# A change to a kernel

A Trainium2 kernel in raw Bass. Each change is traced through the code before it is run; then its result is given, and at the end why.

## The inputs

From the reference program:

~~~python
kernel_name = 'mk_prb_d1_jaxref_r4_2107a5'
_drawn_inputs = setup_inputs
def setup_inputs(seed: int=0):
    np.random.seed(seed)
    _w = jnp.asarray
    def _L0_attn_setup():
        import jax, jax.numpy as jnp
        import numpy as np
        DIM = 256
        HEADS = 16
        HEAD_DIM = DIM // HEADS
        DECAY = 0.95
        EPS = 1e-05
        def _decay_mask(S, dtype):
            idx = jnp.arange(S)
            diff = (idx[:, None] - idx[None, :]).astype(jnp.float32)
            mask = jnp.where(diff >= 0, jnp.exp(diff * np.log(DECAY)), 0.0)
            return mask.astype(dtype)
        key = jax.random.key(seed)
        ks = jax.random.split(key, 11)
        B, S, D = (2, 512, DIM)
        s = 1.0 / np.sqrt(D)
        inp = {'x': jax.random.normal(ks[0], (B, S, D), dtype=jnp.float32), 'Wq': jax.random.normal(ks[1], (D, D), dtype=jnp.float32) * s, 'bq': jnp.zeros((D,), jnp.float32), 'Wk': jax.random.normal(ks[2], (D, D), dtype=jnp.float32) * s, 'bk': jnp.zeros((D,), jnp.float32), 'Wv': jax.random.normal(ks[3], (D, D), dtype=jnp.float32) * s, 'bv': jnp.zeros((D,), jnp.float32), 'Wo': jax.random.normal(ks[4], (D, D), dtype=jnp.float32) * s, 'bo': jnp.zeros((D,), jnp.float32), 'gamma': jnp.ones((D,), jnp.float32), 'beta': jnp.zeros((D,), jnp.float32)}
        return inp
    _L0_attn_in = _L0_attn_setup()
    def _L0_ffn_setup():
        import jax, jax.numpy as jnp
        import numpy as np
        NUM_EXPERTS = 8
        EXPERT_CAPACITY = 2.0
        key = jax.random.key(seed)
        k1, k2, k3, k4 = jax.random.split(key, 4)
        B, T, C, H, E = (4, 1024, 256, 1024, NUM_EXPERTS)
        x = jax.random.normal(k1, (B, T, C), jnp.float32)
        gate_w = jax.random.normal(k2, (C, E), jnp.float32) * 0.02
        w1 = jax.random.normal(k3, (E, C, H), jnp.float32) * 0.02
        w2 = jax.random.normal(k4, (E, H, C), jnp.float32) * 0.02
        return {'x': x, 'gate_w': gate_w, 'w1': w1, 'w2': w2}
    _L0_ffn_in = _L0_ffn_setup()
    _d = {'L0_attn_x': _L0_attn_in['x'], 'L0_attn_Wq': _L0_attn_in['Wq'], 'L0_attn_bq': _L0_attn_in['bq'], 'L0_attn_Wk': _L0_attn_in['Wk'], 'L0_attn_bk': _L0_attn_in['bk'], 'L0_attn_Wv': _L0_attn_in['Wv'], 'L0_attn_bv': _L0_attn_in['bv'], 'L0_attn_Wo': _L0_attn_in['Wo'], 'L0_attn_bo': _L0_attn_in['bo'], 'L0_attn_gamma': _L0_attn_in['gamma'], 'L0_attn_beta': _L0_attn_in['beta'], 'L0_ffn_gate_w': _L0_ffn_in['gate_w'], 'L0_ffn_w1': _L0_ffn_in['w1'], 'L0_ffn_w2': _L0_ffn_in['w2']}
    _x0 = _d['L0_attn_x']
    _d['L0_attn_x'] = jax.random.normal(jax.random.fold_in(jax.random.key(seed), 1), (32, 512, 256), dtype=_x0.dtype)
    del _x0
    return _d
def setup_inputs(seed=0):
    import zlib
    import numpy as np
    out = dict(_drawn_inputs(seed))
    spreads = {'L0_attn_bq': (0.0, 0.1),
     'L0_attn_bk': (0.0, 0.1),
     'L0_attn_bv': (0.0, 0.1),
     'L0_attn_bo': (0.0, 0.8),
     'L0_attn_gamma': (1.0, 0.2),
     'L0_attn_beta': (0.0, 0.1)}
    factors = {'L0_ffn_gate_w': 3.37, 'L0_ffn_w1': 2.975, 'L0_ffn_w2': 2.904}
    for name, (base, spread) in spreads.items():
        noise = np.random.default_rng([zlib.crc32(name.encode()), seed]).standard_normal(out[name].shape)
        drawn = base * np.exp(spread * noise) if base else spread * noise
        out[name] = jnp.asarray(drawn.astype(out[name].dtype))
    for name, factor in factors.items():
        out[name] = (out[name] * factor).astype(out[name].dtype)
    return out
~~~

## The kernel

This version passes the check below. Parts that the changes do not touch are left out, as marked.

~~~python
from contextlib import ExitStack
import concourse.bass as bass
from concourse import mybir
F32 = mybir.dt.float32
F32R = mybir.dt.float32r
I32 = mybir.dt.int32
U32 = mybir.dt.uint32
ALU = mybir.AluOpType
ACT = mybir.ActivationFunctionType
AX = mybir.AxisListType
P = 128
B, S, D = 32, 512, 256
HEADS, HD = 16, 16
E, FF = 8, 1024
CAP = 2 * S // E
DH = D // P
TT = S // P
FT = FF // P
PAIRS = P // (2 * HD)
DECAY = 0.95
EPS = 1e-5
MAGIC = 1597463007.0
NEWTON = 3
# ... lines 24 to 55 stand in the diff
    LOG2E = 1.4426950408889634
    LN2_HI, LN2_LO = 0.693359375, -2.12194440054690581e-4
    ROUND = 12582912.0
    COEF = [1 / 5040, 1 / 720, 1 / 120, 1 / 24, 1 / 6, 0.5, 1.0, 1.0]
    STEPS = 19
# ... lines 61 to 63 left out
    def __init__(self, ctx, nc, cst):
        def sb(name, shape, dt=F32):
            return ctx.enter_context(nc.sbuf_tensor(name, shape, dt))
        def sem(name):
            return ctx.enter_context(nc.semaphore(name))
        self.cst = cst
# ... lines 70 to 72 left out
        self.rows = [sb("rows0", [P, S]), sb("rows1", [P, S])]
# ... lines 74 to 80 left out
        self.soft = sem("softmax_step")
# ... lines 82 to 137 left out
    def take_rows(self, dve, g, bank):
        dve.wait_ge(self.rows_mm, g + 1)
        dve.tensor_copy(self.rows[0][:], bank[:]).then_inc(self.rows_ready, 1)
    def top_eight(self, dve, g, k, par):
        wait_apart(dve, self.rows_ready, g + 1, self.passed)
        wait_apart(dve, self.replaced, self.ROUNDS * g + k, self.passed)
        wait_apart(dve, self.kept, 2 * (self.ROUNDS * g + k), self.passed)
        dve.max(self.best[:], self.rows[par][:]).then_inc(self.max_ready, 1)
    def their_index(self, dve, g, k, par):
        wait_apart(dve, self.max_ready, self.ROUNDS * g + k + 1, self.passed)
        dve.max_index(self.besti[:], self.best[:], self.rows[par][:]).then_inc(self.index_ready, 1)
    def strike(self, dve, g, k, par):
        dve.match_replace(self.rows[1 - par][:], self.best[:], self.rows[par][:],
                          -1.0).then_inc(self.replaced, 1)
        col = bass.ds(8 * k, 8)
        if g:
            dve.wait_ge(self.top_mm, g)
        dve.tensor_copy(self.top[:, col], self.best[:]).then_inc(self.kept, 1)
        wait_apart(dve, self.index_ready, self.ROUNDS * g + k + 1, self.passed)
        dve.tensor_copy(self.topi[:, col], self.besti[:]).then_inc(self.kept, 1)
    def whole_round(self, dve, g, k):
        self.top_eight(dve, g, k, k % 2)
        self.their_index(dve, g, k, k % 2)
        self.strike(dve, g, k, k % 2)
    def as_float(self, dve, g):
        dve.wait_ge(self.kept, 2 * self.ROUNDS * (g + 1))
        dve.tensor_copy(self.topf, self.topi[:]).then_inc(self.top_float, 1)
        dve.wait_ge(self.top_float, g + 1)
        dve.tensor_scalar(self.topf, self.topf, self.cst[:, C_OFF + g:C_OFF + g + 1], None,
                          ALU.add).then_inc(self.top_ready, 1)
# ... lines 168 to 176 left out
def attention_block(nc, x, xn_d, out, wq, wk, wv, wo, gw, w1, bvr, cst_d, vec_d, cst, vec,
                    route, s1, w_in, res, out_stored):
    with ExitStack() as ctx:
        def sb(name, shape, dt=F32):
            return ctx.enter_context(nc.sbuf_tensor(name, shape, dt))
        def sem(name):
            return ctx.enter_context(nc.semaphore(name))
        VG = D + 2 * E
# ... lines 185 to 188 left out
        w_hi = [None if i == 2 else sb(f"w_hi{i}", [P, DH, D], F32R) for i in range(4)]
        w_lo = [sb(f"w_lo{i}", [P, DH, D], F32R) for i in range(4)]
        vg_hi = sb("vg_hi", [P, DH, VG], F32R)
        xb = [sb(f"x{i}", [P, TT, D]) for i in range(2)]
        xn = sb("xn", [P, TT, D])
        vraw = sb("v_unbiased", [P, TT, VG])
        st = sb("ln_stats", [P, TT, 6])
        mv = sb("ln_mv", [P, TT, 2])
        ln_ve, ln_r, ln_a, ln_m = (sb(f"ln_{n}", [P, TT]) for n in ("ve", "r", "a", "m"))
        x_hi = sb("x_hi", [P, DH, S], F32R)
        x_lo = sb("x_lo", [P, DH, S], F32R)
        q32 = sb("q32", [P, DH, S])
        qm = [sb(f"q_parity{i}", [P, DH, 2, S]) for i in range(2)]
        qd = [sb(f"q_decayed{i}", [P, DH, S]) for i in range(2)]
# ... lines 203 to 209 stand in the diff
        o32 = sb("o32", [P, DH, S])
        ost = sb("o_stats", [P, DH, 6])
        gm = sb("g_moments", [P, DH, 2])
        gs = sb("g_means", [P, DH, 2])
        gn_ve, gn_r, gn_a, gn_m, gn_s, gn_b = (sb(f"gn_{n}", [P, DH]) for n in ("ve", "r", "a", "m", "s", "b"))
# ... lines 215 to 221 stand in the diff
        w_hi_act = sem("w_hi_by_act")
        w_hi_pool = sem("w_hi_by_pool")
# ... lines 224 to 226 left out
        ln_st = sem("ln_st")
        ln_mv = sem("ln_mv_ready")
        ln_chain = sem("ln_chain")
# ... lines 230 to 235 left out
        q32_ready = sem("q32_ready")
        k32_ready = sem("k32_ready")
        qm_ready = sem("qm_ready")
        qd_ready = sem("qd_ready")
        v_mm = sem("v_mm")
        v_out = sem("v_bank_read")
        vm_ready = sem("vm_ready")
        scored = sem("scored")
        kt_ready = sem("kt_ready")
        kn_ready = sem("kn_ready")
        t_mm = sem("t_mm")
        tm_ready = sem("tm_ready")
        s_mm = sem("s_mm")
        s_ready = sem("s_ready")
        av_done = sem("av_done")
# ... lines 251 to 253 left out
        o_ready = sem("o_ready")
        ost_ready = sem("ost_ready")
        omv_ready = sem("omv_ready")
# ... lines 257 to 263 stand in the diff
        res_in = sem("res_in")
        res_ready = sem("res_ready")
# ... lines 266 to 272 stand in the diff
        def heads(buf, t):
            return buf[:, t, :].rearrange("p (a x) -> p a x", a=2)
        x_v = x.rearrange("b (t p) c -> b p t c", p=P)
# ... lines 276 to 298 stand in the diff
            sp.dma_start(xb[0][:], x_v[0]).then_inc(x_in[0], 16)
            sp.dma_start(cst[:], cst_d).then_inc(consts_in, 16)
            sp.dma_start(vec[:], vec_d).then_inc(consts_in, 16)
            sp.dma_start(bv[:], bvr).then_inc(consts_in, 16)
# ... lines 303 to 305 left out
            sp.dma_start(xb[1][:], x_v[1]).then_inc(x_in[1], 16)
            sp.wait_ge(w_split, 5)
            sp.dma_start(s1[:], w1[0].rearrange("(h p) f -> p h f", p=P)).then_inc(w_in, 16)
            def one(b, par):
                if has(b - 2):
# ... lines 311 to 324 stand in the diff
        @block.gpsimd
        def _(pool):
# ... lines 327 to 366 stand in the diff
                f, fp, a = b + 1, 1 - par, b - 1
# ... lines 368 to 402 stand in the diff
            def query_by_parity(f, fp, h):
                act.wait_ge(q32_ready, 2 * f + h + 1)
                act.activation(qm[fp][:, h, 0, :], q32[:, h, :], ACT.Copy, scale=parity(0))
                act.activation(qm[fp][:, h, 1, :], q32[:, h, :], ACT.Copy,
                               scale=parity(1)).then_inc(qm_ready, 1)
# ... lines 408 to 411 left out
            def key_natural(f, h):
                act.wait_ge(t_mm, f)
                act.wait_ge(kt_ready, 2 * f + h + 1)
                for m in (2 * h, 2 * h + 1):
# ... lines 416 to 422 stand in the diff
            def projected(a, h):
                act.wait_ge(yt_mm, 2 * a)
                act.wait_ge(wo_mm, 2 * a + h + 1)
                act.activation(o32[:, h, :], fb[h][:], ACT.Identity,
                               bias=vec[:, V_BO + h:V_BO + h + 1]).then_inc(o_ready, 1)
            def norm(l, par, t):
                if t == 0:
                    act.wait_ge(ln_chain, LS * l + LS)
                    act.wait_ge(xn_stored, 16 * l)
                    act.wait_ge(xnt_ready, 2 * l)
                act.activation(xn[:, t, :], xb[par][:, t, :], ACT.Identity, scale=ln_r[:, t:t + 1],
                               bias=ln_m[:, t:t + 1]).then_inc(xn_ready, 1)
            def x_high(l, h):
                act.wait_ge(v_mm, TT * l)
# ... lines 437 to 443 stand in the diff
                f, fp, a, l = b + 1, 1 - par, b - 1, b + 2
                if has(a):
                    for s in range(2):
                        attn_high(a, s)
                if has(f):
                    for h in range(DH):
                        query(f, h)
# ... lines 451 to 494 stand in the diff
                dve.wait_ge(consts_in, 16 * 8)
                for i in range(4):
# ... lines 497 to 500 left out
                    hi = vg_hi[:, :, 0:D] if i == 2 else w_hi[i][:]
                    dve.tensor_tensor(w_lo[i][:], wst[:, i], hi.bitcast(F32), ALU.subtract).then_inc(w_split, 1)
                dve.wait_ge(w_hi_pool, 2)
                dve.tensor_tensor(vg_hi[:, :, D + E:], gst_w[:], vg_hi[:, :, D:D + E].bitcast(F32),
                                  ALU.subtract).then_inc(w_split, 1)
# ... lines 506 to 512 stand in the diff
                                  mask.unsqueeze(1).broadcast_to([P, 16, SUB]), ALU.mult).then_inc(s_ready, 1)
            def a_split(a, s):
                dve.wait_ge(ahi_ready, 2 * a + s + 1)
                dve.tensor_tensor(a_lo[:].rearrange("p h (c u i) -> p h c u i", u=2, i=SUB)[:, :, :, s, :],
                                  ob[:, s, :].rearrange("p (h c i) -> p h c i", h=DH, i=SUB),
                                  a_hi[:].rearrange("p h (c u i) -> p h c u i", u=2, i=SUB)[:, :, :, s, :]
                                  .bitcast(F32), ALU.subtract).then_inc(alo_ready, 1)
            def x_split(l, h):
                dve.wait_ge(xhi_ready, 2 * l + h + 1)
# ... lines 522 to 540 stand in the diff
                for h in range(DH):
                    dve.scalar_tensor_tensor(gm[:, h, 1:2], gm[:, h, 0:1], gm[:, h, 0:1], gm[:, h, 1:2],
                                             ALU.mult, ALU.add).then_inc(gm_ready, 1)
            def group_means(a):
                dve.wait_ge(gst_mm, a + 1)
                dve.tensor_copy(gs[:].rearrange("p h s -> p (h s)"), sbk[:, 3, 0:2 * DH]).then_inc(gs_ready, 1)
            def residual(a, j):
                dve.wait_ge(res_in, 16 * a + 16)
                dve.wait_ge(yt_mm, 2 * a + j + 1)
# ... lines 550 to 619 stand in the diff
            def product(dst, terms):
                for i, (w, m) in enumerate(terms):
                    last = pe.matmul(dst, w, m, start=i == 0, stop=i == len(terms) - 1)
                return last
            def three(hi, lo, mhi, mlo):
                return [(hi, mhi), (hi, mlo), (lo, mhi)]
            def turn_x(b, l, h):
                pe.wait_ge(xn_ready, TT * l + TT)
                if has(l - 1):
                    pe.wait_ge(kn_ready, TT * (l - 1) + 2 * h + 2)
                for t in range(TT):
                    last = pe.transpose(fb[h][:, t * P:(t + 1) * P], xn[:, t, h * P:(h + 1) * P], ident)
# ... lines 632 to 638 stand in the diff
                if j < 2:
                    if has(b - 2):
                        pe.wait_ge(res_ready, 2 * b - 4 + j + 1)
                else:
                    pe.wait_ge(q32_ready, 2 * f + h + 1)
# ... lines 644 to 674 left out
            def turn_keys(f, fp, h):
                if h == 0:
                    pe.wait_ge(k32_ready, 2 * f + 2)
                pe.wait_ge(v_out, TT * f + h + 3)
                for m in (2 * h, 2 * h + 1):
                    for g in range(DH):
                        at = (m - 2 * h) * D + g * P
                        last = pe.transpose(fb[h][:, at:at + P], k32[fp][:, g, m * P:(m + 1) * P], ident)
                last.then_inc(kt_ready, 1)
            def scores(b, par, z):
                if z == 0:
                    pe.wait_ge(s_ready, 4 * b)
                    pe.wait_ge(k32_ready, 2 * b + 2)
                    pe.wait_ge(tm_ready, b + 1)
                    pe.wait_ge(qm_ready, 2 * b + 2)
# ... lines 690 to 696 stand in the diff
                    for h in range(DH):
                        for s in range(2):
                            toks = slice(c * P + s * SUB, c * P + (s + 1) * SUB)
                            for p in range(PAIRS):
                                rows = slice(32 * p, 32 * p + 32)
                                at = (c - 2 * z) * 256 + h * P
# ... lines 703 to 747 stand in the diff
                            n = NSUB - 2 - 2 * m
                            at = (PAIRS * h + p) * 32
# ... lines 750 to 755 stand in the diff
                            at = (PAIRS * h + p) * 32
                            last = pe.matmul(bank[32 * p:32 * p + 32, 2 * m, h, :], kn[0:SUB, m, at:at + 32],
                                             own(slice(0, SUB), m, h, p), start=False, stop=m == TT - 1,
                                             skip_group_check=True)
                last.then_inc(t_mm, 1)
# ... lines 761 to 766 left out
            def turn_y(b, a, j):
# ... lines 768 to 772 left out
                else:
                    pe.wait_ge(o_ready, 2 * a + j + 1)
                for t in range(2):
                    for h in range(DH):
                        last = pe.transpose(fb[j][:, t * D + h * P:t * D + (h + 1) * P],
                                            o32[:, h, (2 * j + t) * P:(2 * j + t + 1) * P], ident)
# ... lines 779 to 819 stand in the diff
            return ctx.enter_context(nc.sbuf_tensor(name, shape, dt))
        def ps(name):
            return ctx.enter_context(nc.psum_tensor(name, [P, 512], F32))
        def sem(name):
            return ctx.enter_context(nc.semaphore(name))
# ... lines 825 to 840 left out
        passed = sem("pool_waits_passed")
# ... lines 842 to 845 left out
        dve_passed = sem("dve_waits_passed")
        route.passed = dve_passed
# ... lines 848 to 858 left out
        y_ready = sem("y_ready")
# ... lines 860 to 863 left out
        out_rows = out.rearrange("b s c -> (b s) c")
# ... lines 865 to 881 left out
            def one(e, par, first, last):
                if not last:
                    if first:
                        sp.wait_ge(first_lo, 4)
                    else:
                        sp.wait_ge(w_lo, PIECES * e)
                    load(e + 1)
            experts(sp, one)
        @block.gpsimd
        def _(pool):
            W = DH * FF // PIECES
# ... lines 893 to 1083 left out
def build(nc, x, wq, wk, wv, wo, gw, w1, w2, bvr, cst_d, vec_d, out):
    xn_d = nc.dram_tensor("xn_rows", [B * S, D], F32).ap()
    with ExitStack() as ctx:
        cst = ctx.enter_context(nc.sbuf_tensor("cst", [P, C_N], F32))
        vec = ctx.enter_context(nc.sbuf_tensor("vec", [P, V_N], F32))
        route = Routing(ctx, nc, cst)
# ... lines 1090 to 1092 left out
        out_stored = ctx.enter_context(nc.semaphore("out_stored"))
# ... lines 1094 to 1096 left out
def constants():
    import numpy as np
    i = np.arange(P)
    c = np.zeros((P, C_N), np.float32)
    c[:, C_ID:C_ID + P] = np.eye(P)
    d = (np.arange(SUB)[None, :] - (i % SUB)[:, None]).astype(np.float64)
# ... lines 1103 to 1109 stand in the diff
    for m in range(TT):
        c[:, C_KD + m] = np.exp((S / 2.0 - P * m - i) * np.log(DECAY))
# ... lines 1112 to 1134 left out
~~~

## The check

Each version is built for the chip and then run in the instruction-level simulator with its race detector on. The run must end, and the outputs must be finite and agree with the reference within bounds. A version can fail by a data race, a semaphore race, a deadlock, NaN or inf, wrong values, a read of memory that it has not written, or a refusal by the build. The simulator fills memory that was never written with NaN and refuses most reads of bytes that still belong to an earlier tile.

## Change 1, to the kernel above

~~~diff
--- before.py
+++ after.py
@@ -24,32 +24,30 @@
 SUB = P // 2
 NSUB = S // SUB
 SOFTMAX_SPLIT = 10
-RS = 2 + 4 * NEWTON
+RS = 1 + 3 * NEWTON
 LS = RS + 2
+GS = RS + 5
 GRP = 4
 NG = B // GRP
 BE = B * E
 C_ID, C_MASK, C_G, C_BD, C_QD, C_PAR, C_KD, C_OFF, C_N = \
-    0, 128, 192, 320, 448, 960, 962, 966, 968
+    0, 128, 192, 320, 352, 864, 866, 870, 872
 V_BQ, V_BK, V_BO, V_GA, V_BE, V_N = 0, 2, 4, 6, 8, 10
 def wait_apart(eng, sem, value, passed):
     eng.wait_ge(sem, value)
     if not isinstance(value, int):
         eng.sem_inc(passed, 1)
-def rsqrt_steps(eng, var, ve, r, a, chain, base, passed):
-    k = 0
+def rsqrt_steps(eng, ve, r, a, chain, base):
     def step(ins):
-        nonlocal k
-        k += 1
+        nonlocal base
+        base += 1
         ins.then_inc(chain, 1)
-        wait_apart(eng, chain, base + k, passed)
-    step(eng.tensor_scalar(ve, var, EPS, None, ALU.add))
+        eng.wait_ge(chain, base)
     step(eng.tensor_scalar(r.bitcast(I32), ve.bitcast(I32), -0.5, MAGIC, ALU.mult, ALU.add))
     for _ in range(NEWTON):
         step(eng.tensor_tensor(a, r, r, ALU.mult))
-        step(eng.tensor_tensor(a, a, ve, ALU.mult))
-        step(eng.tensor_scalar(a, a, -0.5, 1.5, ALU.mult, ALU.add))
-        step(eng.tensor_tensor(r, r, a, ALU.mult))
+        step(eng.scalar_tensor_tensor(a, a, -0.5, ve, ALU.mult, ALU.mult))
+        step(eng.scalar_tensor_tensor(r, a, 1.5, r, ALU.add, ALU.mult))
 class Routing:
     GB = P // E
     ROUNDS = CAP // 8
@@ -203,7 +201,7 @@
         k32 = [sb(f"k{i}", [P, DH, S]) for i in range(2)]
         kn = sb("k_natural", [P, TT, D])
         vm = [sb(f"v_parity{i}", [P, TT, VW]) for i in range(2)]
-        tm = [sb(f"state{i}", [P, NSUB - 1, DH, P]) for i in range(2)]
+        tm = [sb(f"state{i}", [P, NSUB - 1, DH, 2 * HD]) for i in range(2)]
         s_sb = [sb(f"s_sb{i}", [P, PAIRS, 512]) for i in range(2)]
         a_hi = sb("a_hi", [P, DH, S], F32R)
         a_lo = sb("a_lo", [P, DH, S], F32R)
@@ -215,7 +213,6 @@
         fb = [ctx.enter_context(nc.psum_tensor(f"front{i}", [P, 512], F32)) for i in range(2)]
         sbk = ctx.enter_context(nc.psum_tensor("scores", [P, PAIRS, 512], F32))
         ob = ctx.enter_context(nc.psum_tensor("attn", [P, 2, 512], F32))
-        pool_passed = sem("pool_passed")
         dve_passed = sem("dve_passed")
         route.passed = dve_passed
         consts_in = sem("consts_in")
@@ -257,7 +254,6 @@
         gm_ready = sem("gm_ready")
         gst_mm = sem("gst_mm")
         gs_ready = sem("gs_ready")
-        gn_chain = sem("gn_chain")
         gn_ready = sem("gn_ready")
         y_ready = sem("y_ready")
         yt_mm = sem("yt_mm")
@@ -266,7 +262,7 @@
         ident = cst[:, C_ID:C_ID + P]
         mask = cst[:, C_MASK:C_MASK + SUB]
         gones = cst[:, C_G:C_G + P]
-        bdm = cst[:, C_BD:C_BD + P]
+        bdm = cst[:, C_BD:C_BD + 2 * HD]
         qdec = cst[:, C_QD:C_QD + S]
         def parity(a):
             return cst[:, C_PAR + a:C_PAR + a + 1]
@@ -276,23 +272,11 @@
         xn_v = xn_d.rearrange("(b t p) c -> b p t c", p=P, t=TT)
         out_v = out.rearrange("b (t p) c -> b p t c", p=P)
         MID = Routing.GB
-        def passes(eng, one):
-            for b in range(-2, 2):
-                one(b, b % 2)
-            with eng.Fori(1, MID // 2) as i:
-                one(2 * i, 0)
-                one(2 * i + 1, 1)
-            one(MID, 0)
-            one(MID + 1, 1)
-            with eng.Fori(MID // 2 + 1, B // 2 - 2) as i:
-                one(2 * i, 0)
-                one(2 * i + 1, 1)
-            for b in range(B - 4, B + 1):
+        def passes(one):
+            for b in range(-2, B + 1):
                 one(b, b % 2)
         def has(b):
-            return not isinstance(b, int) or 0 <= b < B
-        def least(value):
-            return max(value, 0) if isinstance(value, int) else value
+            return 0 <= b < B
         block = ctx.enter_context(nc.Block())
         @block.sync
         def _(sp):
@@ -311,14 +295,14 @@
                     sp.wait_ge(res_ready, 2 * b - 2)
                     sp.dma_start(out_v[b - 2], res[:]).then_inc(out_stored, 16)
                 if has(b - 1):
-                    sp.wait_ge(out_stored, least(16 * b - 16))
+                    sp.wait_ge(out_stored, max(16 * b - 16, 0))
                     sp.dma_start(res[:], x_v[b - 1]).then_inc(res_in, 16)
                 if has(b + 2):
                     sp.wait_ge(xn_ready, TT * b + 3 * TT)
                     sp.dma_start(xn_v[b + 2], xn[:]).then_inc(xn_stored, 16)
                     if has(b + 4):
                         sp.dma_start(xb[par][:], x_v[b + 4]).then_inc(x_in[par], 16)
-            passes(sp, one)
+            passes(one)
             sp.wait_ge(res_ready, 2 * B)
             sp.dma_start(out_v[B - 1], res[:]).then_inc(out_stored, 16)
             sp.wait_ge(xn_stored, 16 * B)
@@ -327,40 +311,41 @@
             for i in range(2):
                 pool.memset(vm[i][:], 0.0).then_inc(vm_zero, 1)
             def ln_factor(l):
-                wait_apart(pool, ln_mv, TT * l + TT, pool_passed)
-                pool.tensor_scalar(ln_m[:], mv[:, :, 0], -1.0, None, ALU.mult).then_inc(ln_chain, 1)
-                rsqrt_steps(pool, mv[:, :, 1], ln_ve[:], ln_r[:], ln_a[:], ln_chain, LS * l + 1,
-                            pool_passed)
-                pool.tensor_tensor(ln_m[:], ln_m[:], ln_r[:], ALU.mult).then_inc(ln_chain, 1)
+                pool.wait_ge(ln_mv, TT * l + TT)
+                pool.tensor_scalar(ln_ve[:], mv[:, :, 1], EPS, None, ALU.add).then_inc(ln_chain, 1)
+                pool.wait_ge(ln_chain, LS * l + 1)
+                rsqrt_steps(pool, ln_ve[:], ln_r[:], ln_a[:], ln_chain, LS * l + 1)
+                pool.scalar_tensor_tensor(ln_m[:], mv[:, :, 0], -1.0, ln_r[:], ALU.mult,
+                                          ALU.mult).then_inc(ln_chain, 1)
             def group_factor(a):
-                wait_apart(pool, gs_ready, a + 1, pool_passed)
-                n = 0
+                n = GS * a
                 def step(ins):
                     nonlocal n
                     n += 1
                     ins.then_inc(gn_ready, 1)
-                    wait_apart(pool, gn_ready, 5 * a + n, pool_passed)
+                    pool.wait_ge(gn_ready, n)
+                pool.wait_ge(gs_ready, a + 1)
                 step(pool.tensor_tensor(gn_m[:], gs[:, :, 0], gs[:, :, 0], ALU.mult))
-                step(pool.tensor_tensor(gn_m[:], gs[:, :, 1], gn_m[:], ALU.subtract))
-                rsqrt_steps(pool, gn_m[:], gn_ve[:], gn_r[:], gn_a[:], gn_chain, RS * a,
-                            pool_passed)
-                wait_apart(pool, y_ready, 2 * a, pool_passed)
+                step(pool.scalar_tensor_tensor(gn_ve[:], gs[:, :, 1], EPS, gn_m[:], ALU.add, ALU.subtract))
+                rsqrt_steps(pool, gn_ve[:], gn_r[:], gn_a[:], gn_ready, n)
+                n += RS
+                pool.wait_ge(y_ready, 2 * a)
                 step(pool.tensor_tensor(gn_s[:], gn_r[:], vec[:, V_GA:V_GA + DH], ALU.mult))
                 step(pool.tensor_tensor(gn_m[:], gs[:, :, 0], gn_s[:], ALU.mult))
                 step(pool.tensor_tensor(gn_b[:], vec[:, V_BE:V_BE + DH], gn_m[:], ALU.subtract))
             def decayed(f, fp, h):
-                wait_apart(pool, av_done, least(2 * f - 2), pool_passed)
-                wait_apart(pool, q32_ready, 2 * f + h + 1, pool_passed)
+                pool.wait_ge(av_done, max(TT * f - TT, 0))
+                pool.wait_ge(q32_ready, 2 * f + h + 1)
                 pool.tensor_tensor(qd[fp][:, h, :], q32[:, h, :], qdec, ALU.mult).then_inc(qd_ready, 1)
             def biased(f, fp, t):
-                wait_apart(pool, av_done, least(2 * f - 2), pool_passed)
-                wait_apart(pool, v_out, TT * f + t + 1, pool_passed)
+                pool.wait_ge(av_done, max(TT * f - TT, 0))
+                pool.wait_ge(v_out, TT * f + t + 1)
                 def spread(ap):
                     return ap.rearrange("p (r a d) -> p r a d", a=2, d=HD)
                 own = heads(vm[fp], t)[:, :, 0:D].rearrange("p a (r z) -> p r a z", z=2 * HD)[:, :, :, 0:HD]
                 pool.tensor_tensor(own, spread(vraw[:, t, 0:D]), spread(bv[:]), ALU.add).then_inc(vm_ready, 1)
             def gates(f):
-                wait_apart(pool, v_out, TT * f + TT, pool_passed)
+                pool.wait_ge(v_out, TT * f + TT)
                 pool.tensor_tensor(route.score[:, :, bass.ds(f * E, E)], vraw[:, :, D:D + E],
                                    vraw[:, :, D + E:], ALU.add).then_inc(scored, 1)
             def one(b, par):
@@ -368,35 +353,39 @@
                 if has(b + 2):
                     ln_factor(b + 2)
                 if has(f):
-                    decayed(f, fp, 0)
-                    if isinstance(f, int) and f < 2:
+                    if f < 2:
                         pool.wait_ge(vm_zero, 2)
-                    for t in range(TT):
-                        biased(f, fp, t)
+                    biased(f, fp, 0)
+                    biased(f, fp, 1)
                 if has(a):
                     group_factor(a)
                 if has(f):
-                    decayed(f, fp, 1)
+                    biased(f, fp, 2)
+                    biased(f, fp, 3)
                     gates(f)
+                    for h in range(DH):
+                        decayed(f, fp, h)
             def first(b, par):
                 one(b, par)
-                if isinstance(b, int) and b == -2:
+                if b == -2:
                     pool.wait_ge(consts_in, 16 * 8)
                     pool.tensor_copy(w_hi[3][:], wst[:, 3]).then_inc(w_hi_pool, 1)
                     pool.tensor_copy(vg_hi[:, :, D:D + E], gst_w[:]).then_inc(w_hi_pool, 1)
-            passes(pool, first)
+            passes(first)
         @block.scalar
         def _(act):
             act.wait_ge(consts_in, 16 * 8)
             for i in range(2):
                 act.activation(w_hi[i][:], wst[:, i], ACT.Copy).then_inc(w_hi_act, 1)
             def attn_high(a, s):
-                act.wait_ge(av_done, 2 * a + 2)
+                act.wait_ge(av_done, TT * a + TT)
                 act.activation(a_hi[:].rearrange("p h (c u i) -> p h c u i", u=2, i=SUB)[:, :, :, s, :],
                                ob[:, s, :].rearrange("p (h c i) -> p h c i", h=DH, i=SUB),
                                ACT.Copy).then_inc(ahi_ready, 1)
             def query(f, h):
-                act.wait_ge(qd_ready, least(2 * f - 1 + h))
+                if f:
+                    act.wait_ge(qd_ready, 2 * f - 1 + h)
+                    act.wait_ge(qm_ready, 2 * f - 1 + h)
                 act.wait_ge(qk_mm, 4 * f + h + 1)
                 act.activation(q32[:, h, :], fb[h][:], ACT.Identity,
                                bias=vec[:, V_BQ + h:V_BQ + h + 1]).then_inc(q32_ready, 1)
@@ -416,7 +405,7 @@
                     act.activation(kn[:, m, :], fb[h][:, (m - 2 * h) * D:(m - 2 * h + 1) * D], ACT.Copy,
                                    scale=cst[:, C_KD + m:C_KD + m + 1]).then_inc(kn_ready, 1)
             def value(f, t):
-                act.wait_ge(vm_ready, least(TT * f - TT + t + 1))
+                act.wait_ge(vm_ready, max(TT * f - TT + t + 1, 0))
                 act.wait_ge(scored, f)
                 act.wait_ge(v_mm, TT * f + t + 1)
                 act.activation(vraw[:, t, :], fb[t % 2][:, 0:VG], ACT.Copy).then_inc(v_out, 1)
@@ -437,7 +426,7 @@
                 act.wait_ge(xnt_ready, 2 * l + h + 1)
                 act.activation(x_hi[:, h, :], fb[h][:], ACT.Copy).then_inc(xhi_ready, 1)
             def scaled(a, h):
-                act.wait_ge(gn_ready, 5 * a + 5)
+                act.wait_ge(gn_ready, GS * a + GS)
                 act.activation(o32[:, h, :], o32[:, h, :], ACT.Identity, scale=gn_s[:, h:h + 1],
                                bias=gn_b[:, h:h + 1]).then_inc(y_ready, 1)
             def one(b, par):
@@ -451,44 +440,43 @@
                     for h in range(DH):
                         key(f, fp, h)
                 if has(a):
-                    projected(a, 0)
-                if has(l):
-                    norm(l, par, 0)
-                if has(a):
-                    projected(a, 1)
+                    for h in range(DH):
+                        projected(a, h)
                 if has(f):
                     value(f, 0)
                     value(f, 1)
                 if has(l):
+                    norm(l, par, 0)
+                if has(f):
+                    value(f, 2)
+                if has(l):
                     norm(l, par, 1)
                     norm(l, par, 2)
                 if has(f):
-                    value(f, 2)
                     value(f, 3)
                 if has(l):
                     norm(l, par, 3)
                 if has(f):
-                    query_by_parity(f, fp, 0)
-                    key_natural(f, 0)
-                    key_natural(f, 1)
-                if has(l):
-                    for h in range(DH):
+                    for h in range(DH):
+                        key_natural(f, h)
+                for h in range(DH):
+                    if has(a):
+                        scaled(a, h)
+                    if has(l):
                         x_high(l, h)
-                if has(a):
-                    for h in range(DH):
-                        scaled(a, h)
-                if has(f):
-                    query_by_parity(f, fp, 1)
-                if isinstance(b, int) and b == -2:
+                if has(f):
+                    for h in range(DH):
+                        query_by_parity(f, fp, h)
+                if b == -2:
                     act.activation(vg_hi[:, :, 0:D], wst[:, 2], ACT.Copy).then_inc(w_hi_act, 1)
-            passes(act, one)
+            passes(one)
         @block.vector
         def _(dve):
             def stats(l, k, par):
                 dve.wait_ge(x_in[par], 16 * k + 16)
                 for t in range(TT):
                     dve.bn_stats(st[:, t, :], xb[par][:, t, :]).then_inc(ln_st, 1)
-                wait_apart(dve, ln_st, TT * l + TT, dve_passed)
+                dve.wait_ge(ln_st, TT * l + TT)
                 for t in range(TT):
                     dve.bn_aggr(mv[:, t, :], st[:, t, :]).then_inc(ln_mv, 1)
             def split_weights():
@@ -506,7 +494,7 @@
             def masked(b, n):
                 z, x2 = n // 2, n % 2
                 dve.wait_ge(s_mm, 2 * b + z + 1)
-                dve.wait_ge(av_done, least(2 * b - 1 + z))
+                dve.wait_ge(av_done, TT * b)
                 banks = slice(2 * x2, 2 * x2 + 2)
                 dve.tensor_tensor(s_sb[z][:, banks, :].rearrange("p k (g i) -> p (k g) i", i=SUB),
                                   sbk[:, banks, :].rearrange("p k (g i) -> p (k g) i", i=SUB),
@@ -522,19 +510,17 @@
                 dve.tensor_tensor(x_lo[:, h, :], fb[h][:], x_hi[:, h, :].bitcast(F32),
                                   ALU.subtract).then_inc(xlo_ready, 1)
             def states(f, fp):
-                dve.wait_ge(av_done, least(2 * f - 2))
+                dve.wait_ge(av_done, max(TT * f - TT, 0))
                 dve.wait_ge(t_mm, f + 1)
                 n = (NSUB - 1) * DH
-                dve.tensor_tensor(tm[fp][:].rearrange("p j h (r x) -> p (j h) r x", r=PAIRS),
-                                  sbk[:, 0, 0:n * 32].rearrange("p (g x) -> p g x", x=32).unsqueeze(2)
-                                  .broadcast_to([P, n, PAIRS, 32]),
-                                  bdm.rearrange("p (r x) -> p r x", r=PAIRS).unsqueeze(1)
-                                  .broadcast_to([P, n, PAIRS, 32]), ALU.mult).then_inc(tm_ready, 1)
-            def group_moments(a):
-                for h in range(DH):
-                    dve.wait_ge(o_ready, 2 * a + h + 1)
-                    dve.bn_stats(ost[:, h, :], o32[:, h, :]).then_inc(ost_ready, 1)
-                wait_apart(dve, ost_ready, 2 * a + 2, dve_passed)
+                dve.tensor_tensor(tm[fp][:].rearrange("p j h x -> p (j h) x"),
+                                  sbk[:, 0, 0:n * 2 * HD].rearrange("p (g x) -> p g x", x=2 * HD),
+                                  bdm.unsqueeze(1).broadcast_to([P, n, 2 * HD]), ALU.mult).then_inc(tm_ready, 1)
+            def group_moments(a, h):
+                dve.wait_ge(o_ready, 2 * a + h + 1)
+                dve.bn_stats(ost[:, h, :], o32[:, h, :]).then_inc(ost_ready, 1)
+            def group_averages(a):
+                dve.wait_ge(ost_ready, 2 * a + 2)
                 for h in range(DH):
                     dve.bn_aggr(gm[:, h, :], ost[:, h, :]).then_inc(omv_ready, 1)
                 dve.wait_ge(omv_ready, 2 * a + 2)
@@ -550,70 +536,60 @@
                 r = res[:, 2 * j:2 * j + 2, :]
                 dve.tensor_tensor(r, fb[j][:].rearrange("p (t c) -> p t c", t=2), r,
                                   ALU.add).then_inc(res_ready, 1)
-            def one(b, par, k, group=None):
-                f, fp, a = b + 1, 1 - par, b - 1
-                if has(b + 2):
-                    stats(b + 2, k + 1, par)
-                if isinstance(b, int) and b == -2:
-                    split_weights()
-                if group == 1:
-                    route.as_float(dve, 0)
+            def softmax(b, par):
+                if par and has(b):
+                    for m in range(SOFTMAX_SPLIT):
+                        route.softmax_step(dve, b // 2, m, scored)
+                elif not par and has(b - 1):
+                    for m in range(SOFTMAX_SPLIT, Routing.STEPS):
+                        route.softmax_step(dve, b // 2 - 1, m, scored)
+            def one(b, par):
+                f, fp, a, g = b + 1, 1 - par, b - 1, b - MID
                 if has(a):
                     for s in range(2):
                         a_split(a, s)
-                if has(b):
-                    masked(b, 0)
-                    masked(b, 1)
-                if par and has(b):
-                    for m in range(SOFTMAX_SPLIT):
-                        route.softmax_step(dve, k, m, scored)
-                elif not par and has(b - 1):
-                    for m in range(SOFTMAX_SPLIT, Routing.STEPS):
-                        route.softmax_step(dve, k - 1, m, scored)
-                if group == 0 and not (isinstance(b, int) and b == MID):
-                    route.top_eight(dve, 0, b - MID, par)
-                if group == 1:
+                if has(b + 2):
+                    stats(b + 2, (b + 2) // 2, par)
+                if b == -2:
+                    split_weights()
+                if b == B:
+                    route.as_float(dve, 0)
                     route.take_top(dve, 0, sbk[:, 0, :])
+                if b in (MID, B):
+                    softmax(b, par)
+                for h in range(DH):
+                    if has(b):
+                        masked(b, h)
+                    if has(a):
+                        group_moments(a, h)
                 if has(a):
-                    group_moments(a)
+                    group_averages(a)
                     group_means(a)
-                if group == 0:
-                    if isinstance(b, int) and b == MID:
-                        route.take_rows(dve, 0, sbk[:, 2, :])
-                        route.top_eight(dve, 0, 0, 0)
-                    route.their_index(dve, 0, b - MID, par)
-                    route.strike(dve, 0, b - MID, par)
-                if group == 1:
+                if b == MID:
+                    route.take_rows(dve, 0, sbk[:, 2, :])
+                if b == B:
                     route.take_rows(dve, 1, sbk[:, 2, :])
                     for r in range(Routing.LAST_PASS_ROUNDS // 2):
                         route.whole_round(dve, 1, r)
                 if has(b):
                     masked(b, 2)
                     masked(b, 3)
+                if 0 <= g < Routing.ROUNDS:
+                    route.whole_round(dve, 0, g)
                 if has(b + 2):
                     for h in range(DH):
                         x_split(b + 2, h)
-                if has(f):
-                    states(f, fp)
                 if has(a):
                     for j in range(2):
                         residual(a, j)
-                if group == 1:
+                if has(f):
+                    states(f, fp)
+                if b not in (MID, B):
+                    softmax(b, par)
+                if b == B:
                     for r in range(Routing.LAST_PASS_ROUNDS // 2, Routing.LAST_PASS_ROUNDS):
                         route.whole_round(dve, 1, r)
-            for b in range(-2, 2):
-                one(b, b % 2, b // 2)
-            with dve.Fori(1, MID // 2) as i:
-                one(2 * i, 0, i)
-                one(2 * i + 1, 1, i)
-            one(MID, 0, MID // 2, group=0)
-            one(MID + 1, 1, MID // 2, group=0)
-            with dve.Fori(MID // 2 + 1, B // 2 - 2) as i:
-                one(2 * i, 0, i, group=0)
-                one(2 * i + 1, 1, i, group=0)
-            for b in range(B - 4, B):
-                one(b, b % 2, b // 2, group=0)
-            one(B, 0, B // 2, group=1)
+            passes(one)
         @block.tensor
         def _(pe):
             pe.wait_ge(consts_in, 16 * 8)
@@ -632,7 +608,7 @@
                 last.then_inc(xnt_ready, 1)
             def query_key(b, f, j):
                 h, i = j % 2, j // 2
-                if isinstance(b, int) and b == -1 and j == 0:
+                if b == -1 and j == 0:
                     pe.wait_ge(w_split, 5)
                 if j == 0:
                     pe.wait_ge(xlo_ready, 2 * f + 2)
@@ -690,7 +666,7 @@
                 else:
                     if has(b - 1):
                         pe.wait_ge(gs_ready, b)
-                    if isinstance(b, int) and b == MID:
+                    if b == MID:
                         pe.wait_ge(route.rows_ready, 1)
                     pe.wait_ge(s_ready, 4 * b + 2)
                 for c in (2 * z, 2 * z + 1):
@@ -703,45 +679,51 @@
                                 last = pe.matmul(sbk[s * SUB:(s + 1) * SUB, p, at:at + P], k32[par][rows, h, toks],
                                                  qm[par][rows, h, :, toks], start=True, stop=True)
                 last.then_inc(s_mm, 1)
-            def values(b, par, z):
-                pe.wait_ge(s_ready, 4 * b + 2 * z + 2)
+            def inter(b, par, z):
                 if z == 0:
                     pe.wait_ge(alo_ready, 2 * b)
-                    pe.wait_ge(vm_ready, TT * b + TT)
                     pe.wait_ge(tm_ready, b + 1)
                     pe.wait_ge(qd_ready, 2 * b + 2)
-                opened = set()
                 for g in range(max(4 * z, 1), 4 * z + 4):
                     c, s = g // 2, g % 2
                     for h in range(DH):
                         at = h * 256 + c * SUB
-                        pe.matmul(ob[:, s, at:at + SUB], tm[par][:, g - 1, h, :],
-                                  qd[par][:, h, g * SUB:(g + 1) * SUB], start=s not in opened, stop=False,
-                                  skip_group_check=True)
-                        opened.add(s)
-                for c in (2 * z, 2 * z + 1):
-                    for h in range(DH):
-                        for a in range(2):
-                            for s in range(2):
-                                rows = slice(s * SUB, (s + 1) * SUB)
-                                for p in range(PAIRS):
-                                    out_rows = slice(32 * p, 32 * p + 32)
-                                    at = h * 256 + c * SUB
-                                    src = (c - 2 * z) * 256 + h * P + a * SUB
-                                    col = a * D + h * P + 32 * p
-                                    last = pe.matmul(ob[out_rows, s, at:at + SUB], vm[par][rows, c, col:col + 32],
-                                                     s_sb[z][rows, p, src:src + SUB], start=False, stop=a == 1,
-                                                     skip_group_check=True)
+                        for p in range(PAIRS):
+                            rows = slice(32 * p, 32 * p + 32)
+                            pe.matmul(ob[rows, s, at:at + SUB], tm[par][rows, g - 1, h, :],
+                                      qd[par][rows, h, g * SUB:(g + 1) * SUB], start=g in (1, 2) and h == 0,
+                                      stop=False, skip_group_check=True)
+            def values(b, par, c):
+                z = c // 2
+                pe.wait_ge(vm_ready, TT * b + TT)
+                pe.wait_ge(s_ready, 4 * b + 2 * z + 2)
+                for h in range(DH):
+                    for a in range(2):
+                        for s in range(2):
+                            rows = slice(s * SUB, (s + 1) * SUB)
+                            for p in range(PAIRS):
+                                out_rows = slice(32 * p, 32 * p + 32)
+                                at = h * 256 + c * SUB
+                                src = (c - 2 * z) * 256 + h * P + a * SUB
+                                col = a * D + h * P + 32 * p
+                                last = pe.matmul(ob[out_rows, s, at:at + SUB], vm[par][rows, c, col:col + 32],
+                                                 s_sb[z][rows, p, src:src + SUB], start=False, stop=a == 1,
+                                                 skip_group_check=True)
                 last.then_inc(av_done, 1)
-            def running_state(b, f, fp):
-                pe.wait_ge(vm_ready, TT * f + TT)
-                if has(b):
-                    pe.wait_ge(s_ready, 4 * b + 4)
-                pe.wait_ge(kn_ready, TT * f + TT)
+            def running_state(b, f, fp, own_half):
                 bank = sbk[:, 0, 0:(NSUB - 1) * DH * 32].rearrange("p (j h x) -> p j h x", h=DH, x=32)
                 def own(rows, m, h, p):
                     at = (PAIRS * h + p) * 32
                     return heads(vm[fp], m)[rows, :, at:at + HD]
+                if not own_half:
+                    pe.wait_ge(vm_ready, TT * f + TT)
+                    if has(b):
+                        pe.wait_ge(s_ready, 4 * b + 4)
+                    pe.wait_ge(kn_ready, TT * f + TT)
+                    earlier_chunks(bank, own)
+                else:
+                    own_chunk(bank, own)
+            def earlier_chunks(bank, own):
                 for m in range(TT - 1):
                     for h in range(DH):
                         for p in range(PAIRS):
@@ -750,6 +732,7 @@
                             pe.matmul(bank[32 * p:32 * p + 32, 2 * m + 1:, h, :], kn[:, m, at:at + 32],
                                       own(slice(0, P), m, h, p).unsqueeze(1).broadcast_to([P, n, 2, HD]),
                                       start=m == 0 and h == 0, stop=False, skip_group_check=True)
+            def own_chunk(bank, own):
                 for m in range(TT):
                     for h in range(DH):
                         for p in range(PAIRS):
@@ -779,41 +762,60 @@
                 last.then_inc(yt_mm, 1)
             def one(b, par):
                 f, fp, a, l = b + 1, 1 - par, b - 1, b + 2
+                if has(f):
+                    query_key(b, f, 0)
+                    query_key(b, f, 1)
+                    query_key(b, f, 2)
                 if has(b):
                     scores(b, par, 0)
                 if has(f):
-                    for j in range(4):
-                        query_key(b, f, j)
+                    query_key(b, f, 3)
                 if has(a):
                     for h in range(DH):
                         project(b, a, h)
-                if has(f):
-                    for t in range(TT):
-                        value_gate(b, f, t)
-                if isinstance(b, int) and b == B:
+                if has(b):
+                    inter(b, par, 0)
+                if has(f):
+                    value_gate(b, f, 0)
+                    value_gate(b, f, 1)
+                if b == B:
                     route.turn_top(pe, 0, sbk[:, 0, :])
                 if has(a):
                     group_sums(b, a)
-                if isinstance(b, int) and b in (MID, B):
+                if b in (MID, B):
                     pe.wait_ge(s_ready, 4 * b + 2 if b == MID else 4 * B)
                     route.turn_rows(pe, 0 if b == MID else 1, sbk[:, 2, :])
+                if has(f):
+                    value_gate(b, f, 2)
+                if has(b):
+                    scores(b, par, 1)
+                if has(f):
+                    value_gate(b, f, 3)
+                if has(b):
+                    inter(b, par, 1)
+                if has(f):
+                    turn_keys(f, fp, 0)
                 if has(b):
                     values(b, par, 0)
-                    scores(b, par, 1)
-                if has(f):
-                    for h in range(DH):
-                        turn_keys(f, fp, h)
+                    values(b, par, 1)
+                if has(f):
+                    turn_keys(f, fp, 1)
+                if has(b):
+                    values(b, par, 2)
                 if has(l):
                     for h in range(DH):
                         turn_x(b, l, h)
                 if has(f):
-                    running_state(b, f, fp)
+                    running_state(b, f, fp, False)
+                if has(a):
+                    turn_y(b, a, 0)
+                if has(f):
+                    running_state(b, f, fp, True)
+                if has(a):
+                    turn_y(b, a, 1)
                 if has(b):
-                    values(b, par, 1)
-                if has(a):
-                    for j in range(2):
-                        turn_y(b, a, j)
-            passes(pe, one)
+                    values(b, par, 3)
+            passes(one)
 def expert_block(nc, xn_d, out, w1, w2, cst, route, s1, w_in, out_stored):
     with ExitStack() as ctx:
         def sb(name, shape, dt=F32):
@@ -1103,7 +1105,7 @@
     c[:, C_MASK:C_MASK + SUB] = np.where(d >= 0, np.exp(d * np.log(DECAY)), 0.0)
     same = (i[None, :] // HD) == (i[:, None] // HD)
     c[:, C_G:C_G + P] = same / HD
-    c[:, C_BD:C_BD + P] = same
+    c[:, C_BD:C_BD + 2 * HD] = np.arange(2 * HD)[None, :] // HD == (i[:, None] // HD) % 2
     c[:, C_QD:C_QD + S] = np.exp((np.arange(S) - S / 2.0) * np.log(DECAY))[None, :]
     for a in range(2):
         c[:, C_PAR + a] = (i // HD) % 2 == a
~~~

### Trace

1. The hunks in order.
 - Constants: `RS`, `LS`, new `GS`, and `C_BD` shrinks to 32 columns. `rsqrt_steps` fuses each Newton step to three instructions.
 - `tm` goes from 128 to 32 columns. `pool_passed` and `gn_chain` are dropped.
 - `passes` is fully unrolled and `least` goes.
 - Pool: `ln_factor` and `group_factor` are fused, waits count `av_done` by `TT`, and `decayed` moves last.
 - ACT: waits on `av_done`, `qm_ready` and `gn_ready`, and a new order.
 - DVE: `masked` waits, narrow `states`, split moments, a new order, and `softmax` mostly last.
 - PE: `inter` is split from `values`, now four increments per batch. `running_state` is in halves, and the order is new.
 - `constants`: a narrow `C_BD` mask.

2. Counts. `RS` = 1+3*3 = 10 matches one seed and nine Newton steps. `LS` = 12: one add, ten, one final. `ln_factor(1)` starts at 12, waits 13, runs to 23, and its last increment gives 24, which is what `norm` awaits. `GS` = 15: two steps, ten, three. For a=1, n runs 15, 17, then 27 after `n += RS`, then 30, and `scaled` waits 30. These close.

3. Arithmetic. a=r², then a=-0.5·a·ve, then r=(a+1.5)·r, the same Newton step. `gn_ve` = (E2+EPS)-mean². `ln_m` = -mean·r. All operands are SBUF, so Pool may touch them.

4. Does late reading of `mv[:, :, 0]` race with the next `stats`? `stats(l+1)` follows `x_split(l)` on DVE, which waits `xhi_ready`, thence `xnt_ready`, `xn_ready` and `ln_chain` 12l+12. The same chain covers Pool rewriting `ln_r` after `norm(l,3)`, even though `norm(l,3)` follows `value(f,3)`. Closed.

5. Constants: 320+32=352, +512=864, +2=866, +4=870, +2=872. The old mask at column 32r+x for row q kept equal heads; for r=q//32 that is x//16 == (q//16)%2, exactly the new mask. `inter` takes rows 32p..32p+31 of `tm` and `qd` and writes output rows 32p.., so the dropped terms were zeros.

6. Are the `start` flags right in `ob`? The flag is set for g=1,h=0 (c=0, s=1) and g=2,h=0 (c=1, s=0), once for every p. The Trainium skill's PSUM page says a first matmul clears its bank over the quadrants it writes, so M=32 clears only quadrant p, and each p has its own. Later g=3..7 find clear bits at new columns and overwrite. `inter(b, par, 1)` issues no start, so nothing is cleared after data lands. Columns c=0, s=0 get no inter term; `values` a=0 overwrites and a=1 adds. Both `inter` calls precede all `values`. Closed.

7. Row tiles. `inter` sends row tiles 0, 32, 64, 96 to one bank, but in separate quadrants. The skill's PSUM page measures a collision for different row tiles of one tiling mode in one bank × quadrant, while also quoting AWS's warning at bank level. Within `inter`, quadrant p always comes from row tile p. Against `values`: `ob` bank 0, quadrant 2 is written from rows 64-95 at g=6, then from rows 0-63. For b<31, `turn_keys` 0 uses the full array between them. For b=31 only the last g=6 matmul (p=3), the eight g=7 matmuls and earlier `values` matmuls stand between; g=7,p=2 reuses the same tile, and matmuls start and complete in order. No semaphore separates them. `inter` takes 32 rows and `values` 64, so they are not of one tiling mode and the measured collision does not cover them; only the bank-level warning leaves a doubt.

8. `ob` reuse: `inter(b,par,0)` waits `alo_ready` 2b, i.e. `a_split(b-1)` done, after `attn_high`, which awaits `av_done` 4a+4. Closed.

9. WAR on double buffers. Pool waits `av_done` 4f-4, all values of f-2. For f=5 it is 16, batches 0..3, and `vm[1]`, `qd[1]` were last read by batch 3. `states(f)` waits the same, and `inter(f-2)` precedes the last `values(f-2)`. `masked(b, n)` waits 4b before rewriting `s_sb`. `query` waits both `qd_ready` and `qm_ready` at 2f-1+h, covering both readers of `q32`.

10. `sbk`. `scores` z=0 waits `tm_ready` b+1, so bank 0 is read. z=1 waits `s_ready` 4b+2 and `gs_ready` b. `group_sums` sits in omitted lines in part, but `gm_ready` comes after `masked(b,1)` in DVE order. `running_state` waits `s_ready` 4b+4. Its second half continues bank 0 with no start, and DVE reads only after `t_mm`. At b=16, `turn_rows` waits 66, and `scores` z=1 waits `rows_ready` 1. At b=32, `turn_top` follows `masked(31,2)` through `as_float`.

11. Deadlock, a middle pass b=5 (a=4, f=6, l=7).
 - PE: QK0-2 need `res_ready` 8 and `q32_ready` 13. ACT `query(6,0)` needs only `qd_ready` and `qm_ready` 11, both from pass 4, and `qk_mm` 25.
 - `scores` z=0 needs `qm_ready` 12 from pass 4. DVE `a_split(4)` needs ACT's first work.
 - `masked` 0 and `group_moments(4,0)` need `scores` and `projected`; PE reaches `project` without them.
 - `group_sums` needs `gm_ready`; DVE's `group_means` needs `group_sums`; then `scores` z=1.
 - ACT `norm(7,0)` needs `stats(7)`, after `a_split` only.
 - `key_natural` needs `turn_keys`, which need `value` 2 and 3, before it in ACT.
 - `scaled` needs `group_factor`, which needs `value` 0,1 and `gs_ready`.
 - `x_high`, then `x_split`, precede `residual` on DVE. `turn_y` 1 follows the own half, so `states` behind `residual` blocks nobody. No cycle; the first lines of `turn_y` are omitted.

12. First passes: b=-2 has only l=0; PE `turn_x` needs `norm(0)`. At b=-1, `query(0)` skips its `qd_ready` and `qm_ready` waits, and `max(…,0)` covers the others. Last, b=32: DVE does `as_float`, `take_top`, then `softmax` part two, ahead of PE's `turn_rows`; PE's `project` needs only `a_split`, which is earlier, and `res_ready` 61 and 62, from pass 31.

13. Routing rounds. g=b-16 runs 0..15, with ROUNDS = 128/8 = 16, and parity k%2 as before. `take_rows` at b=16 precedes round 0. `softmax` covers group b//2 at odd b and group b//2-1 at the next even b, in the old order; at 16 and 32 it runs early, once. `scored` for batch b comes from pass b-1.

14. `gs` reuse: `group_means(a+1)` follows `residual(a)`, which awaits `turn_y`, `scaled` and `gn_ready`. `gn_s` is guarded by `y_ready` 2a. SBUF use shrinks.

15. No certain fault was found. The riskiest new access is the 32-row `inter` into shared `ob` banks. It is closed for data by `start=g in (1, 2) and h == 0` per quadrant and by in-order matmuls, with the bank-level warning on row tiles as the residue. Forecast: it passes.

Verdict before the run: it passes the check (chance of passing: 76 in 100).

### Result

The version was refused by the build.

~~~text
ValueError: I-298: Engine Pool is invalid for TensorScalarPtr instruction. Must be DVE. A scalar_tensor_tensor runs only on the Vector engine (DVE), and the compiler refuses the program. Use nc.vector.scalar_tensor_tensor
  line 369, in first: one(b, par)
  line 354, in one: ln_factor(b + 2)
  line 317, in ln_factor: rsqrt_steps(pool, ln_ve[:], ln_r[:], ln_a[:], ln_chain, LS * l + 1)
  line 49, in rsqrt_steps: step(eng.scalar_tensor_tensor(a, a, -0.5, ve, ALU.mult, ALU.mult))
~~~

## Trying a fix

I-298 says that a `scalar_tensor_tensor` runs only on the Vector engine. The chain shows Pool reaching one through `ln_factor(b + 2)` and `rsqrt_steps` at line 49, the change's `-0.5` step. Step 3 checked the algebra and the memory space, but not the engine. The change put four such calls on Pool: two in each Newton step, the final `ln_m` and the `EPS` step of `group_factor`. A repair has to form the same values from `tensor_tensor` and `tensor_scalar`, with every increment counted. Splitting on Pool keeps the new order and division of work. A Newton step then has four instructions, so `RS` = 1+4*3 = 13. `ln_factor` adds a negation, an add and a product: `LS` = 16. `group_factor` has three before and three after: `GS` = 19. The printed calls under `dve` are legal.

~~~diff
--- before.py
+++ after.py
@@ -25,7 +25,7 @@
 NSUB = S // SUB
 SOFTMAX_SPLIT = 10
-RS = 1 + 3 * NEWTON
-LS = RS + 2
-GS = RS + 5
+RS = 1 + 4 * NEWTON
+LS = RS + 3
+GS = RS + 6
 GRP = 4
 NG = B // GRP
@@ -47,6 +47,7 @@
     for _ in range(NEWTON):
         step(eng.tensor_tensor(a, r, r, ALU.mult))
-        step(eng.scalar_tensor_tensor(a, a, -0.5, ve, ALU.mult, ALU.mult))
-        step(eng.scalar_tensor_tensor(r, a, 1.5, r, ALU.add, ALU.mult))
+        step(eng.tensor_tensor(a, a, ve, ALU.mult))
+        step(eng.tensor_scalar(a, a, -0.5, 1.5, ALU.mult, ALU.add))
+        step(eng.tensor_tensor(r, r, a, ALU.mult))
 class Routing:
     GB = P // E
@@ -313,9 +314,9 @@
             def ln_factor(l):
                 pool.wait_ge(ln_mv, TT * l + TT)
+                pool.tensor_scalar(ln_m[:], mv[:, :, 0], -1.0, None, ALU.mult).then_inc(ln_chain, 1)
                 pool.tensor_scalar(ln_ve[:], mv[:, :, 1], EPS, None, ALU.add).then_inc(ln_chain, 1)
-                pool.wait_ge(ln_chain, LS * l + 1)
-                rsqrt_steps(pool, ln_ve[:], ln_r[:], ln_a[:], ln_chain, LS * l + 1)
-                pool.scalar_tensor_tensor(ln_m[:], mv[:, :, 0], -1.0, ln_r[:], ALU.mult,
-                                          ALU.mult).then_inc(ln_chain, 1)
+                pool.wait_ge(ln_chain, LS * l + 2)
+                rsqrt_steps(pool, ln_ve[:], ln_r[:], ln_a[:], ln_chain, LS * l + 2)
+                pool.tensor_tensor(ln_m[:], ln_m[:], ln_r[:], ALU.mult).then_inc(ln_chain, 1)
             def group_factor(a):
                 n = GS * a
@@ -327,5 +328,6 @@
                 pool.wait_ge(gs_ready, a + 1)
                 step(pool.tensor_tensor(gn_m[:], gs[:, :, 0], gs[:, :, 0], ALU.mult))
-                step(pool.scalar_tensor_tensor(gn_ve[:], gs[:, :, 1], EPS, gn_m[:], ALU.add, ALU.subtract))
+                step(pool.tensor_tensor(gn_ve[:], gs[:, :, 1], gn_m[:], ALU.subtract))
+                step(pool.tensor_scalar(gn_ve[:], gn_ve[:], EPS, None, ALU.add))
                 rsqrt_steps(pool, gn_ve[:], gn_r[:], gn_a[:], gn_ready, n)
                 n += RS
~~~

All four Pool calls become forms that the passing kernel already ran there. For l=1 the chain starts at 16, waits 18, reaches 31 and ends at 32, which `norm` awaits. For a=1 the group chain runs 19, 22, 35, 38, which `scaled` awaits. The early write of `ln_m` is guarded like that of `ln_r`. No buffer is added. The build refusal hid the whole reordered schedule, so a race, a deadlock or a semaphore fault there is the main risk. Chance of passing: 73 in 100.

The patched version passed the check.

The run confirms that Pool builds with the four calls split and that the counts 13, 16 and 19 close; the patched version was not run on a chip. The patch cures the fault. The words "A repair has to" were too strong: the split is needed only if the arithmetic stays on Pool, and issuing the fused calls from the Vector engine would also meet the rule. The patch gives up the fusion on Pool: `ln_factor` again issues 16 instructions and `group_factor` 19, as many as before the change. The new order, the single `gn_ready` chain and the separate `inter` stay. The four splits passed together, and none was tested alone.

## Why change 1 failed

The rule that decides the case is the one in the build's message: the fused instruction belongs to the Vector engine, whatever memory its operands lie in. Before the change these Pool routines issued only `tensor_tensor` and `tensor_scalar`, and the printed fused call, in the group moments, was issued by `dve`. `rsqrt_steps` takes its engine as the argument `eng`, and both of its callers pass `pool`.

On a chip. The build refuses this version, so no program exists and nothing reaches a chip.

The trace in hindsight. Step 3 went wrong. It checked the algebra of the fused forms, then wrote "All operands are SBUF, so Pool may touch them". That settles memory access and says nothing of whether Pool accepts the instruction. The kernel before the change gave the hint, since none of these Pool routines used `scalar_tensor_tensor`. Step 2 counted the increments correctly but treated each fused call as legal.

Step 7 leaned on matmuls completing in order. The Trainium skill's PSUM page quotes AWS: different row tiles may not access one bank at the same time, and software must synchronise them. The patched version keeps those `inter` and `values` lines, so that question stands there too; its simulator pass does not settle it. Step 15 named `inter` as the riskiest access and missed the new instruction on Pool.

To carry over. When a change fuses arithmetic into `scalar_tensor_tensor`, follow the `eng` argument to each caller and check that it is the Vector engine; SBUF operands do not make the instruction legal on Pool.
